# A change to a kernel

A Trainium2 kernel in raw Bass. Each change is traced through the code before it is run; then its result is given, and at the end why.

## The inputs

From the reference program:

~~~python
kernel_name = 'mk_rec_standalone_d1_rec_r8_6c65bb'
~~~

The reference program's inputs, by name, type and shape:

~~~text
r_dense_x: float32 [512, 13]
r_cat_idx: int32 [512, 26]
L0_rec_emb_table: float32 [26, 12500, 128]
L0_rec_Wd1: float32 [13, 512]
L0_rec_bd1: float32 [512]
L0_rec_Wd2: float32 [512, 256]
L0_rec_bd2: float32 [256]
L0_rec_Wdf: float32 [256, 128]
L0_rec_bdf: float32 [128]
L0_rec_Wt1: float32 [479, 1024]
L0_rec_bt1: float32 [1024]
L0_rec_Wt2: float32 [1024, 1024]
L0_rec_bt2: float32 [1024]
L0_rec_Wt3: float32 [1024, 512]
L0_rec_bt3: float32 [512]
L0_rec_Wt4: float32 [512, 256]
L0_rec_bt4: float32 [256]
L0_rec_Wo: float32 [256, 1]
L0_rec_bo: float32 [1]
~~~

## The kernel

This version passes the check below.

~~~python
import concourse.bass as bass
from concourse import mybir
from contextlib import ExitStack
F32 = mybir.dt.float32
F32R = mybir.dt.float32r
I32 = mybir.dt.int32
U32 = mybir.dt.uint32
ALU = mybir.AluOpType
ACT = mybir.ActivationFunctionType
P = 128
N_CAT, N_CONT, E, VOCAB = 26, 13, 128, 12500
BATCH = 512
TILES = BATCH // P
BOT = [N_CONT, 512, 256, E]
NZ = N_CAT + 1
HALF = NZ // 2
PAIRS = NZ * HALF
PAIR_CHUNKS = 3
IC = NZ // PAIR_CHUNKS
PC = IC * HALF
TOP = [PAIRS + E, 1024, 1024, 512, 256]
M1, M2, M3 = (n // P for n in TOP[1:4])
HALF2 = TOP[2] // 2
Q = 4
GROUPS = P // Q
SQ = 32
SETS = 4
SET = P // SETS
BF = P // SET
SET_BLOCKS = 6
BLOCKS = N_CAT
SET_COLUMNS = TILES * SETS * SET_BLOCKS
GROUP_BLOCKS = [4, 3, 4, 2] * 2
NG = len(GROUP_BLOCKS)
GROUP_FROM = [sum(GROUP_BLOCKS[:g]) for g in range(NG)]
ACT_ZT, DVE_ZT = 8, 6
RING = 34
PRODUCTS_1, PRODUCTS_2, PRODUCTS_3 = 6 * PAIR_CHUNKS, 6 * M1, 3 * M2
FEATURES_1 = [{6: [0]}] * 3 + [{}]
FEATURES_2 = [{3: [1], 18: [2], 28: [3], 46: [4]}] * 3 + [{}]
FEATURES_3 = [{1: [5], 8: [6], 12: [7]}] * 2 + [{4: [5], 14: [6]}, {}]
GRAMS_2 = [{10: 0, 34: 1}] * 3 + [{}]
GRAMS_3 = [{5: 2, 15: 3}] * 2 + [{10: 2}, {}]
LATE = TILES - 2
LAYER_4_IN_1 = 4
FIRST_COLUMNS = 2 * SET_BLOCKS
TURN_1, TURN_1B = PRODUCTS_1 - 5, 4
TURN_2 = PRODUCTS_2 // 2 + 6
TURN_2B = 6
TURNS = 5
LAST_TURN = 7
LOADS = [("w2", 0), ("w2", 1), ("w2", 2), ("w1", 0), ("w1", 1), ("w1", 2)] + [("w2", k) for k in range(3, M1)] + [("w3", k) for k in range(0, M2, 2)]
LOADS_12 = PAIR_CHUNKS + M1
IN_FLIGHT = 4
WHOLE_SPLITS = LOADS_12 - 1
SPLITS = [(name, k, 0, TOP[1]) for name, k in LOADS[:WHOLE_SPLITS]]
SPLITS += [("w2", M1 - 1, h * 512, 512) for h in range(2)]
SPLITS += [("w3", k, 0, 512) for k in range(6)]
SPLITS += [("w3", 6, 0, 1024)]
SPLITS_1 = 1 + SPLITS.index(("w1", 2, 0, TOP[1]))
SPLITS_H0, SPLITS_H1 = WHOLE_SPLITS + 5, WHOLE_SPLITS + 8
def split_of_w2(k):
    return max(n for n, s in enumerate(SPLITS) if s[0:2] == ("w2", k))
COLS = {}
_at = 0
for _name, _n in (("bd1", 4), ("bd2", 2), ("bdf", 1), ("bo", 1)):
    COLS[_name] = _at
    _at += _n
N_SMALL = _at
ROW2, ROW3, ROW4, ROWO = 0, TOP[2], TOP[2] + TOP[3], TOP[2] + TOP[3] + TOP[4]
N_ROWS = ROWO + TOP[4]
ROW1 = N_ROWS
def block_column(t, i):
    u, i = divmod(BLOCKS * t + i, BLOCKS // 2)
    if i == SET_BLOCKS:
        return SET_COLUMNS + u
    return 2 * SET_BLOCKS * u + (i if i < SET_BLOCKS else i - 1)
def group_of(i):
    return max(g for g in range(NG) if GROUP_FROM[g] <= i)
def at_least(engine, sem, n):
    if n > 0:
        engine.wait_ge(sem, n)
def build(nc, x_t, cat_idx, emb, small, rows_in, wd1, wd2, wdf, wt1, wt2, wt3, wt4, out):
    ctx = ExitStack()
    with ctx:
        def sb(name, shape, dt=F32, where=ctx):
            return where.enter_context(nc.sbuf_tensor(name, shape, dt))
        def pb(name, shape, dt=F32):
            return ctx.enter_context(nc.psum_tensor(name, shape, dt))
        def sem(name):
            return ctx.enter_context(nc.semaphore(name))
        w1h = sb("w1h", [P, PAIR_CHUNKS, TOP[1]], F32R)
        w2h = sb("w2h", [P, M1, TOP[2]], F32R)
        w3h = sb("w3h", [P, M2, TOP[3]], F32R)
        with ExitStack() as whole:
            w1 = sb("w1", [P, PAIR_CHUNKS, TOP[1]], where=whole)
            w2 = sb("w2", [P, M1, TOP[2]], where=whole)
            w3 = sb("w3", [P, M2, TOP[3]], where=whole)
        w1l = sb("w1l", [P, PAIR_CHUNKS, TOP[1]], F32R)
        w2l = sb("w2l", [P, M1, TOP[2]], F32R)
        w3l = sb("w3l", [P, M2, TOP[3]], F32R)
        w4 = sb("w4", [P, M3, TOP[4]])
        sm = sb("sm", [P, N_SMALL])
        bc = sb("bc", [P, N_ROWS])
        rows = sb("rows", [P, RING, E])
        zt = sb("zt", [P, GROUPS // 2, Q, 32])
        xb = sb("xb", [P, NZ + HALF, SQ])
        xp = sb("xp", [P, NZ, HALF])
        raw = sb("raw", [P, 2, HALF2])
        xth = sb("xth", [P, PAIR_CHUNKS, P], F32R)
        xtl = sb("xtl", [P, PAIR_CHUNKS, P], F32R)
        dense_t = sb("dense_t", [P, BATCH])
        pre = sb("pre", [P, TILES, TOP[1]])
        ident = sb("ident", [P, P])
        row_of = sb("row_of", [P, TILES * BLOCKS], I32)
        a3 = sb("a3", [P, M3, P])
        z4 = sb("z4", [P, 2, TOP[4]])
        logits = sb("logits", [P, P])
        probs = sb("probs", [TILES, P])
        table_warm = sb("table_warm", [P, 1])
        with ExitStack() as start:
            w1d = sb("w1d", [P, TOP[1]], where=start)
            bt1 = sb("bt1", [P, TOP[1]], where=start)
            xc = sb("xc", [N_CONT, BATCH], where=start)
            wd2_sb = sb("wd2_sb", [P, 4, BOT[2]], where=start)
            wdf_sb = sb("wdf_sb", [P, 2, BOT[3]], where=start)
            idx = sb("idx", [P, TILES * BLOCKS], I32, where=start)
            idx_clip = sb("idx_clip", [P, TILES * BLOCKS], I32, where=start)
            idx_neg = sb("idx_neg", [P, TILES * BLOCKS], I32, where=start)
            base = sb("base", [P, TILES * BLOCKS], I32, where=start)
            step = sb("step", [P, SET_COLUMNS], I32, where=start)
            quarter = sb("quarter", [P, 1], where=start)
        a1h = sb("a1h", [P, M1, P], F32R)
        a1l = sb("a1l", [P, M1, P], F32R)
        a2h = sb("a2h", [P, M2, P], F32R)
        a2l = sb("a2l", [P, M2, P], F32R)
        wd1_sb = a3[:].rearrange("p a b -> p (a b)")[0:N_CONT, :]
        flat_pre = pre[:].rearrange("p t n -> p (t n)")
        h1 = flat_pre[:, 0:4 * BATCH].rearrange("p (m b) -> p m b", m=4)
        h2 = flat_pre[:, 4 * BATCH:6 * BATCH].rearrange("p (m b) -> p m b", m=2)
        tp = pb("tp", [P, 2, 512])
        gp = pb("gp", [P, 4, 512])
        mp = pb("mp", [P, 2, 512])
        idx_in = sem("idx_in")
        bottom_in = sem("bottom_in")
        small_in = sem("small_in")
        wd2_in = sem("wd2_in")
        w1d_in = sem("w1d_in")
        bt1_in = sem("bt1_in")
        w4_in = sem("w4_in")
        rows_sem = sem("rows_sem")
        w_mid = sem("w_mid")
        w_in = [sem(f"w_in{n}") for n in range(len(LOADS))]
        step_made = sem("step_made")
        base_made = sem("base_made")
        ident_made = sem("ident_made")
        zeroed = sem("zeroed")
        idx_step = sem("idx_step")
        gathered = [[sem(f"gathered{p}_{g}") for g in range(NG)] for p in range(2)]
        bot_ready = sem("bot_ready")
        bot_out = sem("bot_out")
        pre_ready = sem("pre_ready")
        pre_out = sem("pre_out")
        w_hi = sem("w_hi")
        w_lo = sem("w_lo")
        ft_ready = sem("ft_ready")
        zt_act = sem("zt_act")
        zt_dve = sem("zt_dve")
        gram_ready = sem("gram_ready")
        xb_ready = sem("xb_ready")
        xp_act = sem("xp_act")
        xp_dve = sem("xp_dve")
        pairs_ready = sem("pairs_ready")
        xt_hi = sem("xt_hi")
        xt_lo = sem("xt_lo")
        l1_ready = sem("l1_ready")
        a1_hi = sem("a1_hi")
        a1_lo = sem("a1_lo")
        l2_ready = sem("l2_ready")
        a2_hi = sem("a2_hi")
        a2_lo = sem("a2_lo")
        l3_ready = sem("l3_ready")
        raw_ready = sem("raw_ready")
        turned = sem("turned")
        a3_ready = sem("a3_ready")
        l4_ready = sem("l4_ready")
        z4_ready = sem("z4_ready")
        logits_ready = sem("logits_ready")
        logits_turned = sem("logits_turned")
        probs_ready = sem("probs_ready")
        out_done = sem("out_done")
        def bias(name, m):
            return sm[:, COLS[name] + m:COLS[name] + m + 1]
        def grams_by_column(n):
            return gp[:, 0:2, :].rearrange("p k (g j) -> p j (k g)", j=SQ)[:, 0:n, :]
        def pairs_of(i0, n):
            flat = xb[:].rearrange("p a b -> p (a b)")
            return bass.AP(tensor=flat.tensor, offset=flat.offset + (SQ + 1) * i0 + SQ, ap=[list(flat.ap[0]), [SQ + 1, n], [SQ, HALF]])
        def zt_features(j, f0, f1):
            return zt[:].rearrange("p g q f -> p (g q) f")[:, SET * (j % 2):SET * (j % 2 + 1), f0:f1]
        def transposed(g, n0, nf):
            return gp[:, 2 + g % 2, n0 * SET:(n0 + nf) * SET].rearrange("p (f r) -> p r f", f=nf)
        def split_weights(n):
            name, k, c, size = SPLITS[n]
            if name == "w1":
                return [w[0:PC, k, :] for w in (w1, w1h, w1l)]
            if name == "w2":
                return [w[:, k, c:c + size] for w in (w2, w2h, w2l)]
            return [w[:, k:k + size // 512, :].rearrange("p k n -> p (k n)") for w in (w3, w3h, w3l)]
        def split_bank(n):
            if n >= WHOLE_SPLITS:
                return mp[:, 1 if n < SPLITS_H0 else 0, :]
            rows_of = PC if SPLITS[n][0] == "w1" else P
            return tp[:].rearrange("p k n -> p (k n)")[0:rows_of, :]
        def load_of(n):
            name, k = SPLITS[n][0:2]
            return LOADS.index((name, k - k % 2 if name == "w3" else k))
        block = ctx.enter_context(nc.Block())
        @block.sync
        def _(sp):
            sp.dma_start(idx[:], cat_idx).then_inc(idx_in, 16)
            sp.dma_start(wd1_sb[:], wd1).then_inc(bottom_in, 16)
            sp.dma_start(xc[:], x_t).then_inc(bottom_in, 16)
            sp.dma_start(sm[:], small).then_inc(small_in, 16)
            sp.dma_start(wd2_sb[:].rearrange("p k n -> p (k n)"), wd2).then_inc(wd2_in, 16)
            sp.wait_ge(idx_step, 4)
            sp.dma_start(wdf_sb[:].rearrange("p k n -> p (k n)"), wdf).then_inc(wd2_in, 16)
            def load_to_split(n):
                name, k = LOADS[n]
                if name == "w1":
                    dst, src = w1[0:PC, k, :], wt1[k * PC:(k + 1) * PC, :]
                elif name == "w2":
                    dst, src = w2[:, k, :], wt2[k * P:(k + 1) * P, :]
                else:
                    dst, src = w3[:, k:k + 2, :].rearrange("p k n -> p (k n)"), wt3[:, k // 2, :]
                sp.dma_start(dst, src).then_inc(w_in[n], 16)
            load_to_split(0)
            sp.dma_start(w1d[:], wt1[PAIRS:PAIRS + E, :]).then_inc(w1d_in, 16)
            load_to_split(1)
            sp.dma_start(bt1[:], bass.AP(tensor=rows_in.tensor, offset=rows_in.offset + ROW1, ap=[[0, P], [1, TOP[1]]])).then_inc(bt1_in, 16)
            for n in range(2, LOADS_12):
                if n >= IN_FLIGHT:
                    sp.wait_ge(w_in[n - IN_FLIGHT], 16)
                load_to_split(n)
            sp.wait_ge(gathered[0][NG - 1], 16 * GROUP_BLOCKS[NG - 1])
            for n in range(LOADS_12, LOADS_12 + 2):
                load_to_split(n)
            sp.wait_ge(w_in[LOADS_12], 16)
            sp.dma_start(bc[:], bass.AP(tensor=rows_in.tensor, offset=rows_in.offset, ap=[[0, P], [1, N_ROWS]])).then_inc(rows_sem, 16)
            for n in range(LOADS_12 + 2, len(LOADS)):
                sp.wait_ge(w_in[n - 1], 16)
                load_to_split(n)
            sp.wait_ge(rows_sem, 16)
            sp.wait_ge(w_in[len(LOADS) - 1], 16)
            sp.dma_start(w4[:].rearrange("p k n -> p (k n)"), wt4).then_inc(w4_in, 16)
            sp.wait_ge(probs_ready, 1)
            sp.dma_start(out.rearrange("(t p) c -> t (p c)", p=P), probs[:]).then_inc(out_done, 16)
            sp.wait_ge(out_done, 16)
        @block.gpsimd
        def _(pool):
            pool.iota(step[:], pattern=[[0, SETS * TILES], [VOCAB, SET_BLOCKS]], base=0, channel_multiplier=0).then_inc(step_made, 1)
            pool.memset(ident[:], 0.0).then_inc(ident_made, 1)
            pool.wait_ge(ident_made, 1)
            pool.affine_select(out=ident[:], in_=ident[:], compare_op=ALU.not_equal, fill=1.0, base=0,
                               pattern=[[-1, P]], channel_multiplier=1).then_inc(ident_made, 1)
            pool.wait_ge(idx_step, 4)
            for t in range(TILES):
                for i in range(BLOCKS):
                    n = BLOCKS * t + i
                    if n >= RING:
                        before, was = divmod(n - RING, BLOCKS)
                        pool.wait_ge(ft_ready, NG * before + group_of(was) + 1)
                    if t == 0 and i == SET_BLOCKS:
                        pool.wait_ge(idx_step, 8)
                    c = block_column(t, i)
                    pool.indirect_dma_start(
                        out=rows[:, n % RING, :], out_offset=None, in_=emb.rearrange("c v e -> (c v) e"),
                        in_offset=bass.IndirectOffsetOnAxis(ap=row_of[:, c:c + 1].bitcast(U32), axis=0),
                    ).then_inc(gathered[t % 2][group_of(i)], 16)
        @block.tensor
        def _(pe):
            def bottom():
                pe.wait_ge(bottom_in, 32)
                n = 0
                for m in range(4):
                    at_least(pe, bot_out, n - 1)
                    pe.matmul(mp[:, n % 2, :], wd1_sb[:, m * P:(m + 1) * P], xc[:], start=True, stop=True).then_inc(bot_ready, 1)
                    n += 1
                pe.wait_ge(wd2_in, 32)
                for m in range(2):
                    at_least(pe, bot_out, n - 1)
                    for k in range(4):
                        if m == 0:
                            pe.wait_ge(bot_out, k + 1)
                        last = pe.matmul(mp[:, n % 2, :], wd2_sb[:, k, m * P:(m + 1) * P], h1[:, k, :], start=(k == 0), stop=(k == 3))
                    last.then_inc(bot_ready, 1)
                    n += 1
                for k in range(2):
                    pe.wait_ge(bot_out, 4 + k + 1)
                    last = pe.matmul(mp[:, n % 2, :], wdf_sb[:, k, :], h2[:, k, :], start=(k == 0), stop=(k == 1))
                last.then_inc(bot_ready, 1)
            def dense_products(n):
                t, h = divmod(n, 2)
                if n == 0:
                    pe.wait_ge(bot_out, 7)
                elif n >= 2:
                    pe.wait_ge(pre_out, n - 1)
                pe.matmul(mp[:, (n + 1) % 2, :], dense_t[:, t * P:(t + 1) * P], w1d[:, h * 512:(h + 1) * 512], start=True, stop=True).then_inc(pre_ready, 1)
            def transpose_features(t, g):
                i0, nb = GROUP_FROM[g], GROUP_BLOCKS[g]
                pe.wait_ge(gathered[t % 2][g], 16 * nb * (t // 2 + 1))
                if g == 2:
                    pe.wait_ge(zt_act, ACT_ZT * t + 1)
                elif g == 3:
                    pe.wait_ge(zt_dve, DVE_ZT * t + 2)
                elif g == 4:
                    pe.wait_ge(zt_act, ACT_ZT * t + 3)
                elif g == 5:
                    pe.wait_ge(zt_dve, DVE_ZT * t + 3)
                elif g == 6:
                    pe.wait_ge(zt_act, ACT_ZT * t + 5)
                elif g == 7:
                    pe.wait_ge(zt_dve, DVE_ZT * t + 5)
                for n in range(nb):
                    last = pe.transpose(gp[:, 2 + g % 2, n * P:(n + 1) * P], rows[:, (BLOCKS * t + i0 + n) % RING, :], ident[:])
                last.then_inc(ft_ready, 1)
            def grams(t, j):
                pe.wait_ge(zt_act, ACT_ZT * t + 2 * (j + 1))
                pe.wait_ge(zt_dve, DVE_ZT * t + (1, 3, 4, 6)[j])
                for g in range(GROUPS // SETS * j, GROUPS // SETS * (j + 1)):
                    for q in range(Q):
                        c = SQ * (g % 16)
                        last = pe.matmul(gp[SQ * q:SQ * (q + 1), g // 16, c:c + NZ], zt[:, g % 16, q, :], zt[:, g % 16, q, 0:NZ], start=True, stop=True)
                last.then_inc(gram_ready, 1)
            def transpose_pairs(t):
                for c in range(PAIR_CHUNKS):
                    if c == 0:
                        pe.wait_ge(xp_act, t + 1)
                        pe.wait_ge(xb_ready, 2 * (t + 1))
                    if c == 1:
                        pe.wait_ge(xp_dve, t + 1)
                    src = xp[:, IC * c:IC * (c + 1), :].rearrange("p i d -> p (i d)")
                    last = pe.transpose(gp[0:PC, 1, c * P:(c + 1) * P], src, ident[:])
                last.then_inc(pairs_ready, 1)
            def layer_1(t):
                for n in range(PRODUCTS_1):
                    for g in FEATURES_1[t].get(n, ()):
                        transpose_features(t + 1, g)
                    if n == 0:
                        if t == 0:
                            pe.wait_ge(w_lo, SPLITS_1)
                            pe.wait_ge(pre_out, 2 * TILES)
                        pe.wait_ge(xt_hi, t + 1)
                    if n == 2 * PAIR_CHUNKS:
                        pe.wait_ge(xt_lo, t + 1)
                    if n == LAYER_4_IN_1 and 0 < t <= LATE:
                        layer_4(t - 1)
                    if n == PRODUCTS_1 // 2:
                        at_least(pe, z4_ready, t)
                    if n == TURN_1:
                        if t == 0:
                            pe.wait_ge(w_lo, WHOLE_SPLITS)
                        turn(t, 0)
                    h, r = divmod(n, PRODUCTS_1 // 2)
                    c, part = (r // 2, r % 2) if r < 2 * PAIR_CHUNKS else (r - 2 * PAIR_CHUNKS, 2)
                    a, w = ((xth, w1h), (xth, w1l), (xtl, w1h))[part]
                    last = pe.matmul(mp[:, h, :], a[0:PC, c, :], w[0:PC, c, h * 512:(h + 1) * 512], start=(r == 0), stop=(r == PRODUCTS_1 // 2 - 1))
                    if r == PRODUCTS_1 // 2 - 1:
                        last.then_inc(l1_ready, 1)
            def turn(t, i):
                pe.wait_ge(raw_ready, TURNS * t + i + 1)
                for c in range(4):
                    last = pe.transpose(tp[:, i % 2, c * P:(c + 1) * P], raw[:, i % 2, c * P:(c + 1) * P], ident[:])
                last.then_inc(turned, 1)
            def layer_2(t):
                for n in range(PRODUCTS_2):
                    for g in FEATURES_2[t].get(n, ()):
                        transpose_features(t + 1, g)
                    if n in GRAMS_2[t]:
                        grams(t + 1, GRAMS_2[t][n])
                    if n == TURN_1B:
                        turn(t, 1)
                    if n == TURN_2:
                        turn(t, 2)
                    h, k, part = n // (3 * M1), n % (3 * M1) // 3, n % 3
                    if t == 0 and h == 0 and part == 0:
                        pe.wait_ge(w_lo, 1 + split_of_w2(k))
                    if t == 0 and n == PRODUCTS_2 // 2:
                        pe.wait_ge(w_lo, SPLITS_H0)
                    cols = slice(h * HALF2, (h + 1) * HALF2)
                    if h == 0 and k % 4 == 0 and part == 0:
                        pe.wait_ge(a1_hi, 2 * t + k // 4 + 1)
                    if h == 0 and k % 4 == 0 and part == 2:
                        pe.wait_ge(a1_lo, 2 * t + k // 4 + 1)
                    a, w = ((a1h, w2h), (a1h, w2l), (a1l, w2h))[part]
                    last = pe.matmul(mp[:, h, :], a[:, k, :], w[:, k, cols], start=(k == 0 and part == 0), stop=(k == M1 - 1 and part == 2))
                    if k == M1 - 1 and part == 2:
                        last.then_inc(l2_ready, 1)
            def layer_3(t):
                if t == 0:
                    pe.wait_ge(w_lo, SPLITS_H1)
                for n in range(PRODUCTS_3):
                    if t == 0 and n == 3 * SPLITS[-1][1]:
                        pe.wait_ge(w_lo, len(SPLITS))
                    for g in FEATURES_3[t].get(n, ()):
                        transpose_features(t + 1, g)
                    if n in GRAMS_3[t]:
                        grams(t + 1, GRAMS_3[t][n])
                    if n == TURN_2B:
                        turn(t, 3)
                    k, part = n // 3, n % 3
                    if k % 4 == 0 and part == 0:
                        pe.wait_ge(a2_hi, 2 * t + k // 4 + 1)
                    if k % 4 == 0 and part == 2:
                        pe.wait_ge(a2_lo, 2 * t + k // 4 + 1)
                    a, w = ((a2h, w3h), (a2h, w3l), (a2l, w3h))[part]
                    last = pe.matmul(mp[:, 0, :], a[:, k, :], w[:, k, :], start=(n == 0), stop=(n == PRODUCTS_3 - 1))
                last.then_inc(l3_ready, 1)
            def last_layer_3(t):
                for half in range(2):
                    for h in range(2):
                        for n in range(PRODUCTS_3 // 2):
                            if half == 0 and h == 1 and n == 0:
                                turn(t, 3)
                            if half == 1 and h == 1 and n == LAST_TURN:
                                last_turn(t, 0)
                            k, part = 4 * half + n // 3, n % 3
                            if h == 0 and n == 0:
                                pe.wait_ge(a2_hi, 2 * t + half + 1)
                            if h == 0 and n == 2:
                                pe.wait_ge(a2_lo, 2 * t + half + 1)
                            a, w = ((a2h, w3h), (a2h, w3l), (a2l, w3h))[part]
                            last = pe.matmul(gp[:, 2 + h, 0:TOP[3] // 2], a[:, k, :], w[:, k, h * 2 * P:(h + 1) * 2 * P],
                                             start=(half == 0 and n == 0), stop=(half == 1 and n == PRODUCTS_3 // 2 - 1))
                        if half == 1:
                            last.then_inc(l3_ready, 1)
            def last_turn(t, h):
                pe.wait_ge(raw_ready, TURNS * t + 4 + h + 1)
                for c in range(2):
                    last = pe.transpose(tp[:, h, c * P:(c + 1) * P], raw[:, 0, (2 * h + c) * P:(2 * h + c + 1) * P], ident[:])
                last.then_inc(turned, 1)
            def layer_4(t):
                if t == 0:
                    pe.wait_ge(w4_in, 16)
                for k in range(M3):
                    if t < TILES - 1 and k == 0:
                        pe.wait_ge(a3_ready, t + 1)
                    if t == TILES - 1 and k == 2:
                        last_turn(t, 1)
                    if t == TILES - 1 and k % 2 == 0:
                        pe.wait_ge(a3_ready, t + 1 + k // 2)
                    last = pe.matmul(mp[:, 1, 0:TOP[4]], a3[:, k, :], w4[:, k, :], start=(k == 0), stop=(k == M3 - 1))
                last.then_inc(l4_ready, 1)
            def keep_warm(n):
                pe.matmul(mp[:, 1, 0:n], ident[:], w1d[:, 0:n], start=True, stop=True)
            bottom()
            pe.wait_ge(ident_made, 2)
            transpose_features(0, 0)
            transpose_features(0, 1)
            pe.wait_ge(w1d_in, 16)
            for m in range(2):
                dense_products(m)
            transpose_features(0, 2)
            grams(0, 0)
            transpose_features(0, 3)
            dense_products(2)
            grams(0, 1)
            transpose_features(0, 4)
            for m in range(3, 5):
                dense_products(m)
            transpose_features(0, 5)
            dense_products(5)
            grams(0, 2)
            dense_products(6)
            pe.wait_ge(pre_out, 7)
            keep_warm(512)
            keep_warm(512)
            transpose_features(0, 6)
            keep_warm(512)
            transpose_features(0, 7)
            keep_warm(256)
            grams(0, 3)
            dense_products(7)
            keep_warm(512)
            transpose_pairs(0)
            keep_warm(256)
            for t in range(LATE):
                layer_1(t)
                layer_2(t)
                layer_3(t)
                transpose_pairs(t + 1)
                turn(t, 4)
            t = LATE
            layer_1(t)
            layer_2(t)
            layer_3(t)
            transpose_features(t + 1, 7)
            turn(t, 4)
            grams(t + 1, 3)
            layer_4(t)
            transpose_pairs(t + 1)
            t = TILES - 1
            layer_1(t)
            layer_2(t)
            last_layer_3(t)
            layer_4(t)
            pe.wait_ge(logits_ready, TILES)
            pe.transpose(mp[:, 0, 0:P], logits[:], ident[:]).then_inc(logits_turned, 1)
        @block.scalar
        def _(sc):
            def split_hi(n):
                weights, high, _ = split_weights(n)
                sc.wait_ge(w_in[load_of(n)], 16)
                if n == len(SPLITS) - 1:
                    sc.wait_ge(w_in[len(LOADS) - 1], 16)
                sc.copy(high, weights).then_inc(w_hi, 1)
                if n < SPLITS_H1:
                    at_least(sc, w_lo, n)
                    if n == WHOLE_SPLITS:
                        sc.wait_ge(raw_ready, 2)
                    if n == SPLITS_H0:
                        sc.wait_ge(raw_ready, 3)
                    sc.copy(split_bank(n).bitcast(F32R), weights).then_inc(w_mid, 1)
            def bottom_out(n):
                name, m, dst = (("bd1", n, h1[:, n, :]) if n < 4 else ("bd2", n - 4, h2[:, n - 4, :]) if n < 6 else ("bdf", 0, dense_t[:]))
                sc.wait_ge(bot_ready, n + 1)
                sc.activation(dst, mp[:, n % 2, :], ACT.Relu, bias=bias(name, m)).then_inc(bot_out, 1)
            def features(t, g):
                j = g // 2
                sc.wait_ge(ft_ready, NG * t + g + 1)
                at_least(sc, gram_ready, SETS * t + j - 1)
                sc.copy(zt_features(j, 0, 16), transposed(g, 0, 16)).then_inc(zt_act, 1)
                if t == 0 and g == 0:
                    sc.wait_ge(bot_out, 7)
                n = GROUPS // SETS
                sc.copy(zt[:, n * (j % 2):n * (j % 2 + 1), :, N_CAT].rearrange("p g q -> p q g"),
                        dense_t[:, t * P:(t + 1) * P].rearrange("p (q g) -> p q g", q=Q)[:, :, n * j:n * (j + 1)]).then_inc(zt_act, 1)
            def pairs_out(t):
                sc.wait_ge(xb_ready, 2 * t + 1)
                sc.copy(xp[:, 0:NZ - HALF, :], pairs_of(0, NZ - HALF)).then_inc(xp_act, 1)
                sc.wait_ge(pairs_ready, t + 1)
                sc.copy(xth[0:PC, :, :].rearrange("p c b -> p (c b)"), gp[0:PC, 1, 0:PAIR_CHUNKS * P]).then_inc(xt_hi, 1)
            def layer_1_hi(t, h):
                sc.wait_ge(turned, TURNS * t + h + 1)
                sc.activation(a1h[:, 4 * h:4 * h + 4, :].rearrange("p m b -> p (m b)"), tp[:, h, :], ACT.Relu).then_inc(a1_hi, 1)
            def layer_2_hi(t, h):
                sc.wait_ge(turned, TURNS * t + 2 + h + 1)
                sc.activation(a2h[:, 4 * h:4 * h + 4, :].rearrange("p m b -> p (m b)"), tp[:, h, :], ACT.Relu).then_inc(a2_hi, 1)
            def relu_3(t):
                sc.wait_ge(turned, TURNS * t + 5)
                sc.activation(a3[:].rearrange("p m b -> p (m b)"), tp[:, 0, :], ACT.Relu).then_inc(a3_ready, 1)
            def sigmoid():
                sc.wait_ge(logits_turned, 1)
                sc.activation(probs[:], mp[0:TILES, 0, 0:P], ACT.Sigmoid, bias=sm[0:TILES, COLS["bo"]:COLS["bo"] + 1]).then_inc(probs_ready, 1)
            sc.wait_ge(ident_made, 2)
            sc.activation(table_warm[:], ident[:, 0:1], ACT.Sigmoid)
            sc.wait_ge(small_in, 16)
            for n in range(4):
                bottom_out(n)
            split_hi(0)
            split_hi(1)
            bottom_out(4)
            split_hi(2)
            bottom_out(5)
            bottom_out(6)
            sc.wait_ge(zeroed, 2)
            features(0, 0)
            split_hi(3)
            features(0, 2)
            split_hi(4)
            split_hi(5)
            features(0, 4)
            split_hi(6)
            split_hi(7)
            split_hi(8)
            features(0, 6)
            split_hi(9)
            pairs_out(0)
            for t in range(TILES - 1):
                for n in range(PRODUCTS_1):
                    for g in FEATURES_1[t].get(n, ()):
                        if g % 2 == 0:
                            features(t + 1, g)
                layer_1_hi(t, 0)
                for n in range(PRODUCTS_2):
                    if n == TURN_1B:
                        layer_1_hi(t, 1)
                        if t == 0:
                            for k in range(WHOLE_SPLITS, SPLITS_H0 - 2):
                                split_hi(k)
                    for g in FEATURES_2[t].get(n, ()):
                        if g % 2 == 0:
                            features(t + 1, g)
                    if n == PRODUCTS_2 // 2 - 1 and t == 0:
                        for k in range(SPLITS_H0 - 2, SPLITS_H0 + 1):
                            split_hi(k)
                    if n == TURN_2:
                        layer_2_hi(t, 0)
                        if t == 0:
                            for k in range(SPLITS_H0 + 1, len(SPLITS)):
                                split_hi(k)
                for n in range(PRODUCTS_3):
                    for g in FEATURES_3[t].get(n, ()):
                        if g % 2 == 0:
                            features(t + 1, g)
                    if n == TURN_2B:
                        layer_2_hi(t, 1)
                if t < LATE:
                    pairs_out(t + 1)
                    relu_3(t)
                else:
                    relu_3(t)
                    pairs_out(t + 1)
            t = TILES - 1
            layer_1_hi(t, 0)
            layer_1_hi(t, 1)
            layer_2_hi(t, 0)
            layer_2_hi(t, 1)
            for h in range(2):
                sc.wait_ge(turned, TURNS * t + 4 + h + 1)
                sc.activation(a3[:, 2 * h:2 * h + 2, :].rearrange("p m b -> p (m b)"), tp[:, h, 0:2 * P], ACT.Relu).then_inc(a3_ready, 1)
            sigmoid()
        @block.vector
        def _(ve):
            for k in range(BF):
                ve.memset(quarter[SET * k:SET * (k + 1), :], float(k * VOCAB)).then_inc(base_made, 1)
                ve.memset(base[SET * k:SET * (k + 1), SET_COLUMNS:], (BF * SET_BLOCKS + k % 2) * VOCAB).then_inc(base_made, 1)
            ve.wait_ge(step_made, 1)
            ve.wait_ge(base_made, 2 * BF)
            ve.tensor_scalar(base[:, 0:SET_COLUMNS], step[:], float(BF), quarter[:], ALU.mult, ALU.add).then_inc(base_made, 1)
            ve.wait_ge(idx_in, 16)
            ve.wait_ge(base_made, 2 * BF + 1)
            for n, cols in enumerate((slice(0, FIRST_COLUMNS), slice(FIRST_COLUMNS, TILES * BLOCKS))):
                ve.tensor_scalar(idx_clip[:, cols], idx[:, cols], float(-VOCAB), float(VOCAB - 1), ALU.max, ALU.min).then_inc(idx_step, 1)
                ve.wait_ge(idx_step, 4 * n + 1)
                ve.tensor_scalar(idx_neg[:, cols], idx_clip[:, cols], 0.0, float(VOCAB), ALU.is_lt, ALU.mult).then_inc(idx_step, 1)
                ve.tensor_tensor(idx[:, cols], idx_clip[:, cols], base[:, cols], ALU.add).then_inc(idx_step, 1)
                ve.wait_ge(idx_step, 4 * n + 3)
                ve.tensor_tensor(row_of[:, cols], idx[:, cols], idx_neg[:, cols], ALU.add).then_inc(idx_step, 1)
            ve.memset(zt[:, :, :, NZ:SQ], 0.0).then_inc(zeroed, 1)
            ve.memset(logits[:], 0.0).then_inc(zeroed, 1)
            def split_lo(n):
                weights, high, low = split_weights(n)
                if n < SPLITS_H1:
                    ve.wait_ge(w_mid, n + 1)
                    ve.tensor_tensor(low, weights, split_bank(n), ALU.subtract).then_inc(w_lo, 1)
                else:
                    ve.wait_ge(w_hi, n + 1)
                    ve.tensor_tensor(low, weights, high.bitcast(F32), ALU.subtract).then_inc(w_lo, 1)
            def dense_products_out(n):
                t, h = divmod(n, 2)
                if n == 0:
                    ve.wait_ge(bt1_in, 16)
                ve.wait_ge(pre_ready, n + 1)
                ve.tensor_tensor(pre[:, t, h * 512:(h + 1) * 512], mp[:, (n + 1) % 2, :], bt1[:, h * 512:(h + 1) * 512], ALU.add).then_inc(pre_out, 1)
            def features(t, g):
                j = g // 2
                ve.wait_ge(ft_ready, NG * t + g + 1)
                if g % 4 == 1:
                    at_least(ve, gram_ready, SETS * t + j - 1)
                    ve.tensor_copy(zt_features(j, 16, N_CAT), transposed(g, 0, 10)).then_inc(zt_dve, 1)
                    at_least(ve, gram_ready, SETS * t + j)
                    ve.tensor_copy(zt_features(j + 1, 24, N_CAT), transposed(g, 10, 2)).then_inc(zt_dve, 1)
                else:
                    at_least(ve, gram_ready, SETS * t + j - 1)
                    ve.tensor_copy(zt_features(j, 16, 24), transposed(g, 0, 8)).then_inc(zt_dve, 1)
            def turn_sums(t):
                ve.wait_ge(gram_ready, SETS * (t + 1))
                for x, n in ((xb[:, 0:NZ, :], NZ), (xb[:, NZ:NZ + HALF, :], HALF)):
                    ve.transpose(x, grams_by_column(n)).then_inc(xb_ready, 1)
                ve.wait_ge(xb_ready, 2 * (t + 1))
                ve.tensor_copy(xp[:, NZ - HALF:NZ, :], pairs_of(NZ - HALF, HALF)).then_inc(xp_dve, 1)
            def pairs_lo(t):
                ve.wait_ge(xt_hi, t + 1)
                ve.tensor_tensor(xtl[0:PC, :, :].rearrange("p c b -> p (c b)"), gp[0:PC, 1, 0:PAIR_CHUNKS * P],
                                 xth[0:PC, :, :].rearrange("p c b -> p (c b)").bitcast(F32), ALU.subtract).then_inc(xt_lo, 1)
            def layer_1_sum(t, h):
                ve.wait_ge(l1_ready, 2 * t + h + 1)
                ve.tensor_tensor(raw[:, h, :], mp[:, h, :], pre[:, t, h * 512:(h + 1) * 512], ALU.add).then_inc(raw_ready, 1)
            def layer_1_lo(t, h):
                ve.wait_ge(a1_hi, 2 * t + h + 1)
                ve.scalar_tensor_tensor(out=a1l[:, 4 * h:4 * h + 4, :].rearrange("p m b -> p (m b)"), in0=tp[:, h, :], scalar=0.0,
                                        in1=a1h[:, 4 * h:4 * h + 4, :].rearrange("p m b -> p (m b)").bitcast(F32),
                                        op0=ALU.max, op1=ALU.subtract).then_inc(a1_lo, 1)
            def layer_2_sum(t, h):
                ve.wait_ge(l2_ready, 2 * t + h + 1)
                ve.tensor_tensor(raw[:, h, :], mp[:, h, :], bc[:, ROW2 + h * HALF2:ROW2 + (h + 1) * HALF2], ALU.add).then_inc(raw_ready, 1)
            def layer_2_lo(t, h):
                ve.wait_ge(a2_hi, 2 * t + h + 1)
                ve.scalar_tensor_tensor(out=a2l[:, 4 * h:4 * h + 4, :].rearrange("p m b -> p (m b)"), in0=tp[:, h, :], scalar=0.0,
                                        in1=a2h[:, 4 * h:4 * h + 4, :].rearrange("p m b -> p (m b)").bitcast(F32),
                                        op0=ALU.max, op1=ALU.subtract).then_inc(a2_lo, 1)
            def layer_3_sum(t):
                ve.wait_ge(l3_ready, t + 1)
                ve.tensor_tensor(raw[:, 0, :], mp[:, 0, :], bc[:, ROW3:ROW3 + TOP[3]], ALU.add).then_inc(raw_ready, 1)
            def last_layers(t):
                ve.wait_ge(l4_ready, t + 1)
                ve.tensor_tensor(z4[:, 0, :], mp[:, 1, 0:TOP[4]], bc[:, ROW4:ROW4 + TOP[4]], ALU.add).then_inc(z4_ready, 1)
                ve.wait_ge(z4_ready, t + 1)
                ve.scalar_tensor_tensor(out=z4[:, 1, :], in0=z4[:, 0, :], scalar=0.0, in1=bc[:, ROWO:ROWO + TOP[4]], op0=ALU.max,
                                        op1=ALU.mult, accum_out=logits[:, t:t + 1]).then_inc(logits_ready, 1)
            for n in range(3):
                split_lo(n)
            features(0, 1)
            dense_products_out(0)
            dense_products_out(1)
            features(0, 3)
            split_lo(3)
            dense_products_out(2)
            split_lo(4)
            dense_products_out(3)
            dense_products_out(4)
            features(0, 5)
            split_lo(5)
            dense_products_out(5)
            split_lo(6)
            dense_products_out(6)
            split_lo(7)
            split_lo(8)
            features(0, 7)
            turn_sums(0)
            dense_products_out(7)
            pairs_lo(0)
            split_lo(9)
            for t in range(TILES - 1):
                for n in range(PRODUCTS_1):
                    for g in FEATURES_1[t].get(n, ()):
                        if g % 2:
                            features(t + 1, g)
                    if n == PRODUCTS_1 // 2:
                        layer_1_sum(t, 0)
                layer_1_lo(t, 0)
                layer_1_sum(t, 1)
                for n in range(PRODUCTS_2):
                    if n == TURN_1B:
                        layer_1_lo(t, 1)
                        if t == 0:
                            for k in range(WHOLE_SPLITS, SPLITS_H0):
                                split_lo(k)
                            ve.wait_ge(rows_sem, 16)
                    if n == PRODUCTS_2 // 2:
                        layer_2_sum(t, 0)
                    for g in FEATURES_2[t].get(n, ()):
                        if g % 2:
                            features(t + 1, g)
                    if n == TURN_2:
                        if t == 0:
                            split_lo(SPLITS_H0)
                        layer_2_lo(t, 0)
                        if t == 0:
                            for k in range(SPLITS_H0 + 1, len(SPLITS)):
                                split_lo(k)
                layer_2_sum(t, 1)
                for n in range(PRODUCTS_3):
                    for g in FEATURES_3[t].get(n, ()):
                        if g % 2:
                            features(t + 1, g)
                    if n == TURN_2B:
                        layer_2_lo(t, 1)
                if t < LATE:
                    turn_sums(t + 1)
                    layer_3_sum(t)
                    pairs_lo(t + 1)
                    last_layers(t)
                else:
                    layer_3_sum(t)
                    features(t + 1, 7)
                    turn_sums(t + 1)
                    last_layers(t)
                    pairs_lo(t + 1)
            t = TILES - 1
            layer_1_sum(t, 0)
            layer_1_lo(t, 0)
            layer_1_sum(t, 1)
            layer_1_lo(t, 1)
            for h in range(2):
                layer_2_sum(t, h)
                layer_2_lo(t, h)
            for h in range(2):
                ve.wait_ge(l3_ready, t + h + 1)
                ve.tensor_tensor(raw[:, 0, 2 * h * P:2 * (h + 1) * P], gp[:, 2 + h, 0:TOP[3] // 2],
                                 bc[:, ROW3 + 2 * h * P:ROW3 + 2 * (h + 1) * P], ALU.add).then_inc(raw_ready, 1)
            last_layers(t)
def pair_rows():
    rows = []
    for i in range(NZ):
        for d in range(1, HALF + 1):
            lo, hi = sorted((i, (i + d) % NZ))
            rows.append(lo * (2 * NZ - lo - 1) // 2 + hi - lo - 1)
    return rows
def by_partition(w):
    return w.reshape(-1, P, w.shape[1]).transpose(1, 0, 2).reshape(P, -1)
def kernel(**inputs):
    import numpy as np
    import concourse.bacc as bacc
    from concourse.bass_utils import run_bass_kernel_spmd as run
    a = {k.replace("L0_rec_", ""): np.asarray(v) for k, v in inputs.items()}
    small = np.concatenate([np.broadcast_to(a[n], (P, 1)) if n == "bo" else a[n].reshape(-1, P).T for n in COLS], axis=1)
    order = pair_rows() + list(range(PAIRS, PAIRS + E))
    by_set = a["r_cat_idx"].reshape(TILES, Q, SETS, GROUPS // SETS, N_CAT).transpose(0, 2, 3, 1, 4).reshape(TILES, SETS, SET, N_CAT)
    blocks = by_set[..., :BF * SET_BLOCKS].reshape(TILES, SETS, SET, SET_BLOCKS, BF).transpose(4, 2, 0, 1, 3).reshape(P, -1)
    shared = by_set[..., BF * SET_BLOCKS:].reshape(2 * TILES, 2, SET, 2).transpose(1, 3, 2, 0).reshape(P, -1)
    laid_out = {
        "x_t": a["r_dense_x"].T, "cat_idx": np.concatenate([blocks, shared], axis=1), "emb": a["emb_table"], "small": small,
        "rows": np.concatenate([a[n].reshape(1, -1) for n in ("bt2", "bt3", "bt4", "Wo", "bt1")], axis=1), "wd1": a["Wd1"], "wd2": by_partition(a["Wd2"]), "wdf": by_partition(a["Wdf"]),
        "wt1": a["Wt1"][order], "wt2": a["Wt2"], "wt3": by_partition(a["Wt3"]).reshape(P, M2 // 2, -1), "wt4": by_partition(a["Wt4"]),
    }
    nc = bacc.Bacc("TRN2", target_bir_lowering=False, num_devices=1, dynamic_dma_scratch_size=8192)
    arrays, args = {}, []
    for name, x in laid_out.items():
        x = np.ascontiguousarray(x)
        arrays[f"in_{name}"] = x
        args.append(nc.dram_tensor(f"in_{name}", x.shape, mybir.dt.from_np(x.dtype), kind="ExternalInput").ap())
    args.append(nc.dram_tensor("out_0", (BATCH, 1), F32, kind="ExternalOutput").ap())
    build(nc, *args)
    r = run(nc, [arrays], core_ids=[0])
    return r.results[0]["out_0"]
~~~

## The check

Each version is built for the chip and then run in the instruction-level simulator with its race detector on. The run must end, and the outputs must be finite and agree with the reference within bounds. A version can fail by a data race, a semaphore race, a deadlock, NaN or inf, wrong values, a read of memory that it has not written, or a refusal by the build. The simulator fills memory that was never written with NaN and refuses most reads of bytes that still belong to an earlier tile. The race detector takes semaphore waits and drains, with what follows from them, as order. Queue order serves between TensorE's matmuls and transposes, except in the row-tile case below; on another engine it does not order a compute instruction's write after an earlier compute instruction's read, whatever the distance. It also counts as data races, when nothing orders them, two engines on one PSUM bank and 32-partition quadrant, reads included; two matmuls from different row tiles of one tiling mode into one bank and quadrant; and two Pool instructions in which different Q7 cores both read or both write the same 16 partitions, the cores being counted from each operand's start partition. A wait on an engine's compute instruction covers its earlier compute instructions. Most reads of SBUF or PSUM bytes last written under another tensor's name are refused, padding included.

## Change 1, to the kernel above

~~~diff
--- before.py
+++ after.py
@@ -353,6 +353,8 @@
                         pe.wait_ge(xt_hi, t + 1)
                     if n == 2 * PAIR_CHUNKS:
                         pe.wait_ge(xt_lo, t + 1)
+                    if n == 2 and 0 < t <= LATE:
+                        turn(t - 1, 4)
                     if n == LAYER_4_IN_1 and 0 < t <= LATE:
                         layer_4(t - 1)
                     if n == PRODUCTS_1 // 2:
@@ -489,7 +491,6 @@
                 layer_2(t)
                 layer_3(t)
                 transpose_pairs(t + 1)
-                turn(t, 4)
             t = LATE
             layer_1(t)
             layer_2(t)
~~~

### Trace

1. The diff in order.
   - Hunk 1, in `layer_1`: before product `n == 2`, for t = 1 and 2, `turn(t - 1, 4)` is issued. It touches `raw[:, 0, :]`, `tp[:, 0, :]`, `raw_ready`, `turned`.
   - Hunk 2, in the PE body: `turn(t, 4)` after `transpose_pairs(t + 1)` is removed from the loop over `range(LATE)`, t = 0 and 1. The removed call carried `pe.wait_ge(raw_ready, TURNS * t + i + 1)`.

2. Are the calls still one per tile? LATE = 2. Previously turn(0,4) and turn(1,4) came from the loop and turn(2,4) from the `t = LATE` block. Now layer_1(1) gives turn(0,4), layer_1(2) gives turn(1,4), and the block still gives turn(2,4). layer_1(0) and layer_1(3) are excluded by `0 < t <= LATE`. The `turned` increments keep their sequence: 5 from turn(0,4), then 6 from turn(1,0) at `TURN_1` = 13. The counts agree.

3. Could it deadlock? layer_1(1) at n = 0 waits `xt_hi` 2. ACT runs `pairs_out(1)` before `relu_3(0)`, and that needs `pairs_ready` 2, from `transpose_pairs(1)`, already issued. At n = 2 PE waits `raw_ready` 5, from `layer_3_sum(0)`, which needs only `l3_ready` 1 and earlier vector work. At n = 4 `layer_4(0)` waits `a3_ready` 1, from `relu_3(0)`, which needs `turned` 5, issued at n = 2. At n = 6 `xt_lo` 2 comes from `pairs_lo(1)`, which follows `layer_3_sum(0)`. No cycle.

4. Are the moved transposes' own operands safe? They read `raw[:, 0, :]` after `raw_ready` 5. The next writer, `layer_1_sum(1, 0)`, waits `l1_ready` 3, signalled by product n = 8, behind the turn on PE. They write `tp` bank 0, last read by `relu` in `layer_2_hi(0, 0)` and by `layer_2_lo(0, 0)`. Both `a2_hi` and `a2_lo` were waited for in `layer_3(0)`. The `tp` bank differs from the `mp` bank being accumulated, so the open group is undisturbed.

5. What else did the removed wait hold back? Layer 3 of tile 0 accumulates in `mp[:, 0, :]`, and the vector reader is
   `ve.tensor_tensor(raw[:, 0, :], mp[:, 0, :], bc[...], ALU.add).then_inc(raw_ready, 1)`,
   the increment to 5. layer_1(1) writes `mp[:, h, :]` with h = n // 9, so n = 0 and n = 1 go to `mp[:, 0, :]`, the first with `start=True`. Formerly PE had waited for `raw_ready` 5 before that product. Now this wait stands at n = 2, after both writes.

6. Does another wait before n = 0 cover that read? For t = 1 the `t == 0` waits are skipped, and `FEATURES_1[1]` = {6: [0]} adds nothing at n = 0. Only `pe.wait_ge(xt_hi, 2)` remains. It follows ACT's copy to `xth`, ordered after `pairs_ready` 2, hence after `xp_act` 2, `xb_ready` 4 and `xp_dve` 2. The last two are vector increments inside `turn_sums(1)`. The vector order for t < LATE is `turn_sums(t + 1)`, `layer_3_sum(t)`, `pairs_lo(t + 1)`, `last_layers(t)`. So the latest vector instruction known to PE is the `xp_dve` copy, the one just before the read in question. A wait covers earlier instructions, not later ones.

7. Could the chain through `pairs_lo` help? `xt_lo` 2 would cover the read, but that wait is at n = 6. `z4_ready` is waited for at n = 9. Earlier waits in `layer_3(0)` concern `a2_hi`, `a2_lo`, `zt_act`, `zt_dve` and `gram_ready` work, all before `layer_3_sum(0)`, which itself needs layer_3's last product. Nothing orders the read.

8. Is it a fault on the chip too? VectorE reading and TensorE writing one bank and quadrant is the collision the Trainium skill's PSUM page describes, with an error notification and bad data. The product could also overwrite the layer 3 sum before it is read. The same pattern recurs for layer_1(2) against `layer_3_sum(1)`.

9. Weighing: counts, `tp`, `raw` and progress all close. The unordered pair is product n = 0 of layer_1(1) writing `mp` bank 0 against `layer_3_sum(0)` reading it. It lacks an ordering wait on every schedule, so the race detector should report it; wrong values would only be a possible consequence. The forecast is a data race.

Verdict before the run: it fails with a data race (chance of passing: 3 in 100).

### Result

The version failed with a data race.

~~~text
PsumBankConflict: PSUM bank conflict (core 0): PE WRITE(mp) and the earlier DVE READ(mp) both use PSUM bank 6, partitions 0-31, and nothing orders them: the earlier instruction is DVE instruction #74 and engine PE is only synchronized with DVE instructions through #73.
Prior Instruction I-2194 : DVE TensorTensor wait:S[l3_ready]>=1 out=[dt.float32@raw_set:[[1024, 128], [1, 512]]] in=[dt.float32@mp_set:[[1024, 128], [1, 512]], dt.float32@bc_set+1024:[[2048, 128], [1, 512]]] op=AluOpType.add  update:S[raw_ready]++1
Current Instruction I-1037 :  PE Matmult wait:S[xt_hi]>=2 out=[dt.float32@mp_set:[[1024, 128], [1, 512]]] in=[dt.float32r@w1h_set:[[3072, 117], [1, 512]], dt.float32r@xth_set:[[384, 117], [1, 128]]] start_tensor_calc=True stop_tensor_calc=False tile_size=(128, 128) tile_position=(0, 0) 
~~~

## Trying a fix

Steps 5 and 6 found it: DVE #74 is `layer_3_sum(0)` reading `mp` bank 6, and #73 is the `xp_dve` copy that `xt_hi` 2 covers. Product `n == 0` needs `raw_ready` at `TURNS * t`, so that wait returns there; the moved `turn` stays.

~~~diff
--- before.py
+++ after.py
@@ -352,4 +352,5 @@
                             pe.wait_ge(pre_out, 2 * TILES)
                         pe.wait_ge(xt_hi, t + 1)
+                        at_least(pe, raw_ready, TURNS * t)
                     if n == 2 * PAIR_CHUNKS:
                         pe.wait_ge(xt_lo, t + 1)
~~~

For t = 1 and 2 the waits for 5 and 10 put both layer 3 sums before the first writes to `mp` bank 0. At t = 0 `at_least` emits nothing; at t = 3 the count 15 was already reached. `layer_3_sum` needs only earlier PE work, so no cycle forms. `layer_4` waits for `a3_ready`, protecting `tp` bank 0 before the next turn. A hidden second fault is the small remaining risk. Chance of passing: 95 in 100.

The patched version passed the check.

The run confirms that the restored order clears the check, in the simulator; the patched version was not run on a chip. The patch cures the fault: the waits at t = 1 and 2 order exactly the lost reads, and the one at t = 3 repeats what `turn(2, 4)` already waited for. It gives up the overlap of products 0 and 1 with the layer 3 sum and keeps the moved transposes. No further place needs mending.

## Why change 1 failed

The deciding rule, from the check and the Trainium skill's PSUM page, is that two engines on one bank and quadrant need an order, reads included. Before the change, the wait inside `turn(t, 4)` gave it, since the call preceded `layer_1(t + 1)` on PE. On a chip (not run) an overlap would raise `PSUM_COLLISION` with bad reads, or the `start=True` product could overwrite the sum before it is read.

The trace in hindsight. The forecast of a data race was right, and steps 5 and 6 decided it. Step 7 has one slip that does not change its conclusion: it lists `gram_ready` with PE's waits in `layer_3(0)`, but PE only increments that semaphore, and it leaves out the waits on `w_lo`, `gathered` and `raw_ready` 4, none of which covers `layer_3_sum(0)`. The result confirms the pair named in step 9. The patched version keeps the moved turn at `n == 2` and adds only a wait, which supports steps 2 to 4 on counts, progress and the `tp` and `raw` operands in the simulator. The recurrence for `layer_1(2)` in step 8 is covered by the same added line at t = 2.

To carry over. When a call that contains a semaphore wait is moved later on its engine, list each access now issued ahead of that wait, and check whether another wait still covers the reader or writer it ordered, here a VectorE read of a PSUM bank that the next matmul group reuses.
